# A change to a kernel

A Trainium2 kernel in raw Bass. Each change is traced through the code before it is run; then its result is given, and at the end why.

## The inputs

The reference program's inputs, by name, type and shape:

~~~text
L0_attn_x: float32 [8, 512, 128]
L0_attn_Wq: float32 [128, 128]
L0_attn_bq: float32 [128]
L0_attn_Wk: float32 [128, 128]
L0_attn_bk: float32 [128]
L0_attn_Wv: float32 [128, 128]
L0_attn_bv: float32 [128]
L0_attn_Wo: float32 [128, 128]
L0_attn_bo: float32 [128]
L0_attn_Wpk: float32 [128, 128]
L0_attn_bpk: float32 [128]
L0_attn_Wpq: float32 [128, 128]
L0_attn_bpq: float32 [128]
L0_attn_rel_emb: float32 [128, 128]
L0_ffn_W_r: float32 [128, 128]
L0_ffn_W_k: float32 [128, 128]
L0_ffn_W_v: float32 [128, 128]
L0_ffn_mu_r: float32 [128]
L0_ffn_mu_k: float32 [128]
L1_attn_Wq: float32 [128, 128]
L1_attn_Wk: float32 [128, 128]
L1_attn_Wv: float32 [128, 128]
L1_attn_u: float32 [16, 8]
L1_attn_v: float32 [16, 8]
L1_attn_Wo: float32 [128, 128]
L1_attn_bo: float32 [128]
L1_ffn_w1_w: float32 [512, 128]
L1_ffn_w1_s: float32 [512]
L1_ffn_w2_w: float32 [512, 128]
L1_ffn_w2_s: float32 [512]
L1_ffn_h1_w: float32 [512, 512]
L1_ffn_h1_s: float32 [512]
L1_ffn_h2_w: float32 [512, 512]
L1_ffn_h2_s: float32 [512]
L1_ffn_w3_w: float32 [128, 512]
L1_ffn_w3_s: float32 [128]
~~~

## The kernel

This version passes the check below. Parts that the changes do not touch are left out, as marked.

~~~python
from contextlib import ExitStack
import concourse.bass as bass
from concourse import mybir
F32 = mybir.dt.float32
BF16 = mybir.dt.bfloat16
U32 = mybir.dt.uint32
ALU = mybir.AluOpType
ACT = mybir.ActivationFunctionType
AX = mybir.AxisListType
B, T, C = 8, 512, 128
H = 16
DH = C // H
NT = T // 128
NHEAD = B * H
SPAN = 64
REL = 2 * SPAN
HID = 512
KH = HID // 128
EPS = 1e-5
Q_PART = [0, 0, 0, 1, 1, 2]
K_PART = [0, 1, 2, 0, 1, 0]
NTERM = len(Q_PART)
TERM_RUNS = [(0, 3, 0), (3, 2, 1), (5, 1, 2)]
# ... lines 24 to 27 left out
KHI, KLO, QLO, QHI = range(4)
GROUP = 4
NG = NHEAD // GROUP
# ... lines 31 to 37 left out
VC = DH + 1
VW = 32
BASE = 32
SCALE = {0: (3 * DH) ** -0.5, 1: DH ** -0.5}
def build(nc, t):
    top = ExitStack()
    with top:
        sems, held = {}, ExitStack()
        def sem(name):
            if name not in sems:
                sems[name] = held.enter_context(nc.semaphore(name))
            return sems[name]
        def start_phase():
            with nc.Block() as block:
                @block.sync
                def _(sp):
                    for handle in sems.values():
                        sp.sem_inc(handle, BASE)
        def end_phase():
            with nc.Block() as block:
                @block.sync
                def _(sp):
                    for handle in sems.values():
                        sp.sem_clear(handle)
            held.close()
            sems.clear()
        bank = [top.enter_context(nc.psum_tensor(f"bank{i}", [128, 512], F32)) for i in range(8)]
        def dram(name, shape, dt):
            return nc.dram_tensor(name, shape, dt, kind="Internal").ap()
        stack = {0: dram("stack0", [B, NTERM, C, 4, T], BF16), 1: dram("stack1", [B, NTERM, C, 4, T], BF16)}
        consts = dram("consts", [H, R0 - SR, 4, T], BF16)
        values = dram("values", [NG, 128, GROUP * NT * VC], F32)
# ... lines 70 to 75 stand in the diff
            with ExitStack() as ctx:
                def sb(name, shape, dt=F32):
                    return ctx.enter_context(nc.sbuf_tensor(name, shape, dt))
                wpk, wpq, relt = sb("wpk", [C, C]), sb("wpq", [C, C]), sb("relt", [C, REL])
                cols = sb("cols", [C, 4])
                sc = sb("sc", [C, 2])
                negblock = sb("negblock", [C, H])
                pk, pq = sb("pk", [C, REL]), sb("pq", [C, REL])
                d = sb("d", [C, 2, REL])
                e = sb("e", [C, REL + 1])
                e1 = sb("e1", [C, REL + 1])
                kc = sb("kc", [H, REL + T])
                parts = [sb(f"dp{i}", [C, 2, REL], BF16) for i in range(3)]
                kparts = [sb(f"kp{i}", [H, REL + T], BF16) for i in range(3)]
                rest, krest = sb("rest", [C, 2, REL]), sb("krest", [H, REL + T])
                ones, zeros = sb("ones", [SR, T], BF16), sb("zeros", [128, T], BF16)
                zf = sb("zf", [128, REL])
                bias = sb("bias", [C, 4])
                s_in, s_ps, s_pk, s_col, s_d = (sem(n) for n in ("tab_in", "tab_ps", "tab_pk", "tab_col", "tab_d"))
                s_e, s_kps, s_kc, s_part, s_out = (sem(n) for n in ("tab_e", "tab_kps", "tab_kc", "tab_part", "tab_out"))
                s_fill = sem("tab_fill")
                start_phase()
                with nc.Block() as block:
                    @block.sync
                    def _(sp):
                        for dst, src in ((wpk, t["WpkT"]), (wpq, t["WpqT"]), (relt, t["relT"]), (negblock, t["negblock"])):
                            sp.dma_start(dst[:, :], src).then_inc(s_in, 16)
                        for i, n in enumerate(("bq", "bk", "bpk", "bpq")):
                            sp.dma_start(cols[:, i:i + 1], t[n]).then_inc(s_in, 16)
                        sp.wait_ge(s_fill, BASE + 3)
                        zeros_of = lambda many, width: bass.AP(zf[:, :].tensor, 0, [[REL, 128], [0, many], [1, width]])
                        for at in (0, SPAN + T):
                            sp.dma_start(shear_a[:, :, at:at + SPAN].rearrange("s p c -> p s c"), zeros_of(4, SPAN)).then_inc(s_out, 16)
                        rows_b = shear_b.rearrange("s (n p) c -> p (s n) c", p=128)
                        for at in (0, 2 * REL):
                            sp.dma_start(rows_b[:, :, at:at + REL], zeros_of(4 * NT, REL)).then_inc(s_out, 16)
# ... lines 112 to 116 left out
                        for i in range(3):
                            sp.dma_start(table[:, SR + i, 0:REL], kparts[i][:, 0:REL]).then_inc(s_out, 16)
                            sp.dma_start(table[:, SR + i, REL:2 * REL], zeros[0:H, 0:REL]).then_inc(s_out, 16)
# ... lines 120 to 127 left out
                    def _(pe):
                        pe.wait_ge(s_in, BASE + 16 * 8)
                        pe.matmul(bank[0][:, 0:REL], wpk[:, :], relt[:, :], start=True, stop=True).then_inc(s_ps, 1)
                        pe.matmul(bank[1][:, 0:REL], wpq[:, :], relt[:, :], start=True, stop=True).then_inc(s_ps, 1)
                        pe.wait_ge(s_e, BASE + 4)
                        pe.matmul(bank[2][0:H, 0:REL + 1], negblock[:, :], e[:, :], start=True, stop=True).then_inc(s_kps, 1)
                    @block.scalar
                    def _(act):
                        act.wait_ge(s_in, BASE + 16 * 8)
                        nc.scalar.activation(sc[:, 0:1], cols[:, 0:1], ACT.Identity, scale=SCALE[0]).then_inc(s_col, 1)
                        nc.scalar.activation(sc[:, 1:2], cols[:, 3:4], ACT.Identity, scale=SCALE[0]).then_inc(s_col, 1)
                        act.wait_ge(s_ps, BASE + 2)
                        nc.scalar.activation(pk[:, :], bank[0][:, 0:REL], ACT.Identity, bias=cols[:, 2:3]).then_inc(s_pk, 1)
                        act.wait_ge(s_col, BASE + 2)
                        nc.scalar.activation(pq[:, :], bank[1][:, 0:REL], ACT.Identity, bias=sc[:, 1:2], scale=SCALE[0]).then_inc(s_pk, 1)
                    @block.vector
                    def _(v):
# ... lines 145 to 178 left out
                wq, wk, wv = sb("wq", [C, C]), sb("wk", [C, C]), sb("wv", [C, C])
# ... lines 180 to 243 left out
                    def _(act):
                        with act.Fori(0, B // 2) as i:
                            for p in range(2):
                                b = 2 * i + p
                                act.wait_ge(p_ps, BASE + 2 * b + 2)
                                act.wait_ge(p_rest, BASE + b - 1)
                                for arr, src, scale in ((QLO, 0, SCALE[0]), (QHI, 0, SCALE[0]), (KLO, 1, 1.0), (KHI, 1, 1.0)):
                                    last = nc.scalar.activation(full[p][:, arr, :], bank[3 * p + src][:, :], ACT.Identity,
                                                                bias=bias[:, arr:arr + 1], scale=scale)
                                last.then_inc(p_full, 1)
                                act.wait_ge(p_full, BASE + b + 1)
                                act.wait_ge(p_out[p], BASE + 16 * n_out * i)
                                nc.scalar.copy(part[p][:, 0, :, :], full[p][:, :, :]).then_inc(p_hi, 1)
# ... lines 257 to 278 left out
        def attention_phase(layer):
# ... lines 280 to 284 left out
            with ExitStack() as ctx:
                def sb(name, shape, dt=F32):
                    return ctx.enter_context(nc.sbuf_tensor(f"a{layer}_{name}", shape, dt))
                def s(name):
                    return sem(f"a{layer}_{name}")
# ... lines 290 to 296 left out
                ident = sb("ident", [128, 128])
# ... lines 298 to 408 left out
                with nc.Block() as block:
# ... lines 410 to 618 left out
                    def exp_tile(act, h, n):
# ... lines 620 to 622 left out
                        score, _ = tile_banks(h, n)
                        nc.scalar.activation(prob[h.slot % 2][:, n, :], score[:, :], ACT.Exp,
                                             bias=negmax[h.slot % 2][:, n:n + 1]).then_inc(exped, 1)
                    def copy_turned(act, h, k):
# ... lines 627 to 629 left out
                        nc.scalar.copy(probt[h.slot][:, k, :], turned_bank[k][:, :]).then_inc(copied, 1)
                    def group_out(act, h):
                        act.wait_ge(pv_mm, BASE + 16 * (h.use(GROUP) + 1))
                        act.wait_ge(out_written, BASE + 16 * h.use(GROUP))
                        nc.scalar.copy(outs[:, :], cbank[:, :]).then_inc(out_copied, 1)
                    def corr_out(act, h):
                        act.wait_ge(corr_mm, BASE + h.n + 1)
                        act.wait_ge(b_written, BASE + 16 * (h.n - 1))
                        nc.scalar.copy(corr[h.slot % 2][:, :, :], corr_bank[:, :].rearrange("p (n r) -> p n r", n=NT)).then_inc(corr_copied, 1)
                    @block.scalar
                    def _(act):
# ... lines 641 to 645 left out
                        def scalar_step(i, j, left, weighed=True):
                            own = Head(i, j)
                            for k in range(NT):
                                if left >= (k + EXP_AHEAD) // NT:
                                    exp_tile(act, *ahead(i, j, k, EXP_AHEAD))
                                copy_turned(act, own, k)
                                if k == 1 and weighed and j % GROUP == GROUP - 1:
                                    group_out(act, Head(i, j - j % GROUP - GROUP))
                            if rel and left >= CORR_AHEAD:
                                corr_out(act, Head(i, j + CORR_AHEAD))
                        for j in range(FIRST):
                            scalar_step(0, j, NHEAD, weighed=False)
                        with act.Fori(0, loops) as i:
                            for j in range(unroll):
                                scalar_step(i, FIRST + j, NHEAD)
# ... lines 661 to 666 stand in the diff
                def sb(name, shape, dt=F32):
                    return ctx.enter_context(nc.sbuf_tensor(f"d{layer}_{name}", shape, dt))
                def s(name):
                    return sem(f"d{layer}_{name}")
                loads = []
                N_FIRST = 3
                def const(name, shape, src, dt=F32):
                    tile = sb(name, shape, dt)
                    loads.append((tile, src))
                    return tile
                ident = const("ident", [128, 128], t["ident"])
                wo = const("wo", [C, C], t["WoT"] if first else t["Wo"])
                bo = const("bo", [128, C], (t["bo"] if first else t["bo1"]).partition_broadcast(128))
                if first:
                    w_r, w_k, w_v = (const(n, [C, C], t[n]) for n in ("W_rT", "W_kT", "W_vT"))
                    mu = const("mu", [C, 2], t["mu"])
                    wq, wqs, wk, wv = (const(n, [C, C], t[n]) for n in ("Wq", "Wq_swap", "Wk", "Wv"))
                    uv = const("uv", [C, 3], t["uv"])
                    trig = const("trig", [C, 4, T], t["trig"])
                    uvs = sb("uvs", [C, 3])
                    xt1 = sb("xt1", [C, 1 + T])
                    delta, xr, xk = sb("delta", [C, T]), sb("xr", [C, T]), sb("xk", [C, T])
                    kr, kact, gate = sb("kr", [C, T]), sb("kact", [C, T]), sb("gate", [128, NT, C])
                    x2 = sb("x2", [128, NT, C])
                    xt2 = sb("xt2", [C, T])
                    full = sb("full", [C, 4, T])
                    qv = sb("qv", [C, 2, T])
                    rot = sb("rot", [C, 4, T])
                    left = sb("left", [C, 4, T])
                    part = sb("part", [C, 3, 4 * T + 2], BF16)
                    vt = sb("vt", [128, H, NT, VC])
                else:
# ... lines 699 to 703 left out
                    xt1 = sb("xt1", [C, 1 + T])
                    silu, ha, hb, hc = (sb(n, [128, KH, T]) for n in ("silu", "ha", "hb", "hc"))
                    x2 = sb("x2", [128, NT, C])
                head_t, sums, head_n = sb("head_t", [C, T]), sb("sums", [C, T]), sb("head_n", [C, T])
                xin, xb, pre1, pre2, x1 = (sb(n, [128, NT, C]) for n in ("xin", "xb", "pre1", "pre2", "x1"))
                x1n = x1 if first else sb("x1n", [128, NT, C])
                stats, mv = sb("stats", [128, NT, 6]), sb("mv", [128, 2, NT, 2])
                veps, rstd, half = sb("veps", [128, NT]), sb("rstd", [128, 2, NT]), sb("half", [128, NT])
                drop = sb("drop", [128, NT, C])
                c_in, late_in, ready, held_off = s("c_in"), s("late_in"), s("ready"), s("held_off")
# ... lines 714 to 764 left out
                with nc.Block() as block:
# ... lines 766 to 786 left out
                        def write_stacks(b):
                            own = bass.ts(b, H)
                            hold(e["vt"], b + 1)
                            sp.dma_start(values[bass.ts(b, H // GROUP)].rearrange("g p c -> p g c"),
                                         vt[:, :, :, :].rearrange("p (g h) n c -> p g (h n c)", h=GROUP)).then_inc(e["vt_written"], 16)
                            hold(e["lo"], b + 1)
                            for first_term, n, q in TERM_RUNS:
                                dst = stack[1][b, first_term:first_term + n].rearrange("j c a t -> c j a t")
                                sp.dma_start(dst[:, :, 0, :], part[:, 0:n, 0:T]).then_inc(e["written"], 16)
                                for a, at in ((1, T), (2, 2 * T), (3, 3 * T + 1)):
                                    same = bass.AP(part[:, :, :].tensor, q * (4 * T + 2) + at, [[3 * (4 * T + 2), C], [0, n], [1, T]])
                                    sp.dma_start(dst[:, :, a, :], same).then_inc(e["written"], 16)
# ... lines 799 to 818 left out
                        def out_product(b):
                            pe.wait_ge(e["normed"], BASE + b + 1)
                            if first:
                                pe.wait_ge(e["sig"], BASE + b)
                            by_token(pe, out_bank, head_n, wo[:, :], e["out_mm"])
# ... lines 824 to 853 left out
                        def hidden(b, m, dst, w, src, ready, event):
                            for k in range(KH):
                                if m == 0:
                                    pe.wait_ge(ready, BASE + KH * b + k + 1)
                                last = pe.matmul(dst[:, :], w[:, k, 128 * m:128 * m + 128], src[:, k, :], start=(k == 0), stop=(k == KH - 1))
                            last.then_inc(event, 1)
# ... lines 860 to 966 left out
                    def _(v):
                        def normalise(b):
                            v.wait_ge(e["head_in"], BASE + 32 * b + 32)
                            v.reciprocal(sums[:, :], sums[:, :]).then_inc(e["recip"], 1)
                            v.wait_ge(e["recip"], BASE + b + 1)
                            v.tensor_tensor(head_n[:, :], head_t[:, :], sums[:, :], ALU.mult).then_inc(e["normed"], 1)
                            v.wait_ge(e["x_in"], BASE + 16 * b + 16)
                            for n in range(NT):
                                last = v.tensor_tensor(xb[:, n, :], xin[:, n, :], bo[:, :], ALU.add)
                            last.then_inc(e["biased"], 1)
                        def residual1(b):
                            v.wait_ge(e["biased"], BASE + b + 1)
                            v.wait_ge(e["out_mm"], BASE + b + 1)
                            v.tensor_tensor(pre1[:, :, :], out_bank[:, :].rearrange("p (n c) -> p n c", n=NT), xb[:, :, :],
                                            ALU.add).then_inc(e["summed"], 1)
                            v.wait_ge(e["summed"], BASE + b + 1)
                            statistics(v, b, pre1, 1)
# ... lines 984 to 993 left out
                            v.tensor_scalar(kr[:, :], ffn_k_bank[:, :], 0.0, None, ALU.max).then_inc(e["kr"], 1)
# ... lines 995 to 1009 left out
                        def rows2(b):
                            v.wait_ge(e["f_stored"], BASE + 16 * b)
                            rows(v, b, pre2, x2, 2)
# ... lines 1013 to 1017 left out
                        def step0(b, more, load):
# ... lines 1019 to 1021 left out
                            v.wait_ge(e["v_mm"], BASE + b + 1)
# ... lines 1023 to 1026 left out
                            last.then_inc(e["vt"], 1)
                            v.wait_ge(e["qk"], BASE + b + 1)
                            v.tensor_tensor(rot[:, 0, :], qv[:, 0, :], trig[:, 0, :], ALU.mult)
                            v.tensor_tensor(rot[:, 2, :], qv[:, 0, :], trig[:, 2, :], ALU.mult).then_inc(e["r2"], 1)
# ... lines 1031 to 1035 left out
                            v.tensor_tensor(full[:, 3, :], rot[:, 2, :], rot[:, 3, :], ALU.add).then_inc(e["rot"], 1)
# ... lines 1037 to 1041 left out
                            v.tensor_tensor(lf, flat, part[:, 0, 0:4 * T], ALU.subtract).then_inc(e["left"], 1)
                            if more:
                                relu(b + 1)
                            v.wait_ge(e["left"], BASE + b + 1)
                            v.tensor_copy(part[:, 1, 0:4 * T], lf).then_inc(e["mid"], 1)
                            v.wait_ge(e["mid"], BASE + b + 1)
                            v.tensor_tensor(part[:, 2, 0:4 * T], lf, part[:, 1, 0:4 * T], ALU.subtract).then_inc(e["lo"], 1)
# ... lines 1049 to 1051 left out
                        def step1(b, more, load):
                            for m in range(KH):
                                v.wait_ge(e["w2_mm"], BASE + KH * b + m + 1)
                                v.wait_ge(e["silu"], BASE + KH * b + m + 1)
                                v.scalar_tensor_tensor(out=ha[:, m, :], in0=bank[4 + m][:, :], scalar=fs[:, 1, m:m + 1],
                                                       in1=silu[:, m, :], op0=ALU.mult, op1=ALU.mult).then_inc(e["ha"], 1)
                            if more:
                                normalise(b + 1)
                                residual1(b + 1)
                                rows(v, b + 1, pre1, x1n, 1)
                            residual2(b)
                            if more:
                                keep_rows1(b + 1)
                            rows2(b)
                        if first:
                            v.memset(xt1[:, 0:1], 0.0).then_inc(fill, 1)
                            v.memset(vt[:, :, :, DH:VC], 1.0).then_inc(fill, 1)
                            for i in range(3):
                                v.memset(part[:, i, 4 * T:4 * T + 2], 0.0).then_inc(fill, 1)
                            v.wait_ge(fill, BASE + 5)
                        v.wait_ge(c_in, BASE + 16 * N_FIRST)
                        normalise(0)
                        residual1(0)
                        rows(v, 0, pre1, x1n, 1)
                        v.wait_ge(late_in, BASE + 16 * (len(loads) - N_FIRST))
                        keep_rows1(0)
                        if first:
                            token_mix(0)
                            relu(0)
                            residual2(0)
                            rows2(0)
                        steps(v, step0 if first else step1)
        tables_phase()
# ... lines 1085 to 1091 stand in the diff
        dense_phase(1)
def _tables(np):
    k = np.arange(T, dtype=np.float64)
    freq = (1.0 / np.float32(10000.0) ** (np.arange(0, DH, 2, dtype=np.float32) / np.float32(DH))).astype(np.float64)
    sin, cos = (lambda p: np.sin(p[None, :] * freq[:, None])), (lambda p: np.cos(p[None, :] * freq[:, None]))
    own = [np.concatenate([sin(p), sin(p)]) for p in (k, k + T)]
    swap = [np.concatenate([cos(p), -cos(p)]) for p in (k, k + T)]
    trig = np.stack([own[0], swap[0], own[1], swap[1]], 1)
    key = np.concatenate([cos(k), sin(k)]).astype(np.float32)
    bits = []
    left = key.copy()
    for _ in range(3):
        u = left.view(np.uint32)
        r = ((u + np.uint32(0x7FFF) + ((u >> 16) & 1)) >> 16).astype(np.uint32)
        bits.append(r.astype(np.uint16))
        left = left - (r << 16).astype(np.uint32).view(np.float32)
    p, c = np.arange(128)[:, None], np.arange(128)[None, :]
    block = -(np.arange(C)[:, None] // DH == np.arange(H)[None, :]).astype(np.float32)
    return {
        "ident": np.eye(128, dtype=np.float32), "mask0": (c >= p).astype(np.uint32), "mask1": (c >= p + 2).astype(np.uint32),
        "negblock": block, "trig": np.ascontiguousarray(np.tile(trig, (H, 1, 1)).astype(np.float32)),
        "poskey": np.concatenate([bits[i] for i in K_PART]),
    }
def kernel(**inputs):
# ... lines 1116 to 1120 left out
    swap = (np.arange(C) // DH) * DH + (np.arange(C) + DH // 2) % DH
# ... lines 1122 to 1154 left out
~~~

## The check

Each version is built for the chip and then run in the instruction-level simulator with its race detector on. The run must end, and the outputs must be finite and agree with the reference within bounds. A version can fail by a data race, a semaphore race, a deadlock, NaN or inf, wrong values, a read of memory that it has not written, or a refusal by the build. The simulator fills memory that was never written with NaN and refuses most reads of bytes that still belong to an earlier tile. The race detector takes semaphore waits and drains, with what follows from them, as order. Queue order serves between TensorE's matmuls and transposes, except in the row-tile case below; on another engine it does not order a compute instruction's write after an earlier compute instruction's read, whatever the distance. It also counts as data races, when nothing orders them, two engines on one PSUM bank and 32-partition quadrant, reads included; two matmuls from different row tiles of one tiling mode into one bank and quadrant; and two Pool instructions in which different Q7 cores both read or both write the same 16 partitions, the cores being counted from each operand's start partition. A wait on an engine's compute instruction covers its earlier compute instructions. Most reads of SBUF or PSUM bytes last written under another tensor's name are refused, padding included.

## Change 1, to the kernel above

~~~diff
--- before.py
+++ after.py
@@ -70,6 +70,7 @@
         table = dram("table", [H, R0, 2 * REL], BF16)
         heads_out = dram("heads_out", [NHEAD, VW, T], F32)
         resid = dram("resid", [B, T, C], F32)
+        inverse = dram("inverse", [NHEAD, T], F32)
         shear_a = dram("shear_a", [4, 128, PITCH_A], F32)
         shear_b = dram("shear_b", [4, T, PITCH_B], F32)
         def tables_phase():
@@ -661,6 +662,415 @@
                         for j in range(last):
                             scalar_step(loops, FIRST + j, last - 1 - j)
                         group_out(act, Head(loops, FIRST + last - GROUP))
+        def mixing_phase():
+            with ExitStack() as ctx:
+                def sb(name, shape, dt=F32):
+                    return ctx.enter_context(nc.sbuf_tensor(f"m_{name}", shape, dt))
+                def pair(name, shape, dt=F32):
+                    return [sb(f"{name}{i}", shape, dt) for i in range(2)]
+                def s(name):
+                    return sem(f"m_{name}")
+                ident, wo, bo = sb("ident", [128, 128]), sb("wo", [C, C]), sb("bo", [128, C])
+                w_r, w_k, w_v = (sb(n, [C, C]) for n in ("w_r", "w_k", "w_v"))
+                wq, wqs, wk, wv = (sb(n, [C, C]) for n in ("wq", "wqs", "wk", "wv"))
+                mu, uv, uvs = sb("mu", [C, 2]), sb("uv", [C, 3]), sb("uvs", [C, 3])
+                trig = sb("trig", [C, 4, T])
+                w_now, w_old = sb("w_now", [C, 2, C]), sb("w_old", [C, 2, C])
+                sums, inv = sb("sums", [128, B, T // 8]), sb("inv", [128, B, T // 8])
+                head_t, scale_t, xin = pair("head_t", [C, T]), pair("scale_t", [C, T]), pair("xin", [128, NT, C])
+                head_n, xb = sb("head_n", [C, T]), sb("xb", [128, NT, C])
+                pre1, pre2, drop = (sb(n, [128, NT, C]) for n in ("pre1", "pre2", "drop"))
+                x1, x2 = pair("x1", [128, NT, C]), pair("x2", [128, NT, C])
+                stats, mv = sb("stats", [128, 2, NT, 6]), sb("mv", [128, 2, NT, 2])
+                rstd, shift, half = sb("rstd", [128, 2, NT]), sb("shift", [128, 2, NT]), sb("half", [128, NT])
+                veps, minus = sb("veps", [128, 2, NT]), sb("minus", [128, 2, NT])
+                xt1, xt2 = sb("xt1", [C, 1 + T]), sb("xt2", [C, T])
+                kr, kact, gate = sb("kr", [C, T]), sb("kact", [C, T]), sb("gate", [128, NT, C])
+                qv, rot = sb("qv", [C, 2, T]), sb("rot", [C, 4, T])
+                full, part = pair("full", [C, 4 * T]), pair("part", [C, 3, 4 * T + 2], BF16)
+                left, vt = sb("left", [C, 4 * T]), pair("vt", [128, H, NT, VC])
+                HALF = 2 * T
+                first_in, mix_in, const_in, sum_in, inv_out = (s(n) for n in ("first_in", "mix_in", "const_in", "sum_in", "inv_out"))
+                inverted, uvs_set, blank, weighted, half_set = (s(n) for n in ("inverted", "uvs_set", "blank", "weighted", "half_set"))
+                head_in, scale_in, x_in = ([s(f"{n}{i}") for i in range(2)] for n in ("head_in", "scale_in", "x_in"))
+                normed, biased, out_mm, summed1, summed2 = (s(n) for n in ("normed", "biased", "out_mm", "summed1", "summed2"))
+                stat1, aggr1, veps1, rstd1, shift1, row1, flip1_mm, turn1 = (s(n) for n in ("stat1", "aggr1", "veps1", "rstd1", "shift1", "row1", "flip1_mm", "turn1"))
+                stat2, aggr2, veps2, rstd2, shift2, row2, flip2_mm, turn2 = (s(n) for n in ("stat2", "aggr2", "veps2", "rstd2", "shift2", "row2", "flip2_mm", "turn2"))
+                k_mm, r_mm, kv_mm, relu_done, squared, gate_set, gated = (
+                    s(n) for n in ("k_mm", "r_mm", "kv_mm", "relu_done", "squared", "gate_set", "gated"))
+                q_mm, qs_mm, key_mm, v_mm = (s(n) for n in ("q_mm", "qs_mm", "key_mm", "v_mm"))
+                q_out, qs_out, key_out, v_out = (s(n) for n in ("q_out", "qs_out", "key_out", "v_out"))
+                spun, rotated, hi_set, rest, mid_set, lo_set = (s(n) for n in ("spun", "rotated", "hi_set", "rest", "mid_set", "lo_set"))
+                stored, v_written, stack_written = ([s(f"{n}{i}") for i in range(2)] for n in ("stored", "v_written", "stack_written"))
+                N_STACK = 4 * len(TERM_RUNS)
+                q_bank, qs_bank, k_bank, v_bank, ffn_k_bank, flip2_bank, out_bank, flip1_bank = bank
+                gate_bank, kv_bank = out_bank, flip1_bank
+                def stages(i):
+                    return (b if 0 <= b < B else None for b in (i + 2, i + 1, i, i - 1))
+                STEPS = range(-2, B + 1)
+                start_phase()
+                with nc.Block() as block:
+                    @block.sync
+                    def _(sp):
+                        def load_sums(b0, b1):
+                            for b in range(b0, b1):
+                                one = bass.AP(heads_out.tensor, b * H * VW * T + DH * T, [[VW * T, H], [T // 8, 8], [1, T // 8]])
+                                sp.dma_start(sums[:, b, :], one).then_inc(sum_in, 16)
+                        def store_inverse(b0, b1):
+                            dst = bass.AP(inverse.tensor, b0 * H * T, [[T // 8, 128], [H * T, b1 - b0], [1, T // 8]])
+                            sp.dma_start(dst, inv[:, b0:b1, :]).then_inc(inv_out, 16)
+                        def load_head(b):
+                            sp.wait_ge(normed, BASE + b - 1)
+                            sp.dma_start(head_t[b % 2][:, :], heads_out[bass.ts(b, H), 0:DH, :]).then_inc(head_in[b % 2], 16)
+                        def load_scale(b):
+                            rep = bass.AP(inverse.tensor, b * H * T, [[T, H], [0, DH], [1, T]])
+                            sp.dma_start(scale_t[b % 2][:, :], rep).then_inc(scale_in[b % 2], 16)
+                        def load_x(b):
+                            sp.wait_ge(biased, BASE + b - 1)
+                            sp.dma_start(xin[b % 2][:, :, :], t["x"][b].rearrange("(n p) c -> p n c", p=128)).then_inc(x_in[b % 2], 16)
+                        def write_values(b):
+                            sp.wait_ge(v_out, BASE + b + 1)
+                            sp.dma_start(values[bass.ts(b, H // GROUP)].rearrange("g p c -> p g c"),
+                                         vt[b % 2][:, :, :, :].rearrange("p (g h) n c -> p g (h n c)", h=GROUP)).then_inc(v_written[b % 2], 16)
+                        def write_stacks(b):
+                            sp.wait_ge(lo_set, BASE + 2 * b + 2)
+                            for first_term, n, q in TERM_RUNS:
+                                dst = stack[1][b, first_term:first_term + n].rearrange("j c a t -> c j a t")
+                                sp.dma_start(dst[:, :, 0, :], part[b % 2][:, 0:n, 0:T]).then_inc(stack_written[b % 2], 16)
+                                for a, at in ((1, T), (2, 2 * T), (3, 3 * T + 1)):
+                                    same = bass.AP(part[b % 2][:, :, :].tensor, q * (4 * T + 2) + at, [[3 * (4 * T + 2), C], [0, n], [1, T]])
+                                    sp.dma_start(dst[:, :, a, :], same).then_inc(stack_written[b % 2], 16)
+                        def store_rows(b):
+                            sp.wait_ge(row2, BASE + b + 1)
+                            sp.dma_start(resid[b].rearrange("(n p) c -> p n c", p=128), x2[b % 2][:, :, :]).then_inc(stored[b % 2], 16)
+                        load_sums(0, 1)
+                        for dst, src in ((wo, t["WoT"]), (bo, t["bo"].partition_broadcast(128)), (ident, t["ident"])):
+                            sp.dma_start(dst[:, :], src).then_inc(first_in, 16)
+                        load_head(0)
+                        load_x(0)
+                        sp.wait_ge(inverted, BASE + 1)
+                        store_inverse(0, 1)
+                        load_sums(1, B)
+                        sp.wait_ge(inv_out, BASE + 16)
+                        load_scale(0)
+                        for dst, src in ((w_r, t["W_rT"]), (w_k, t["W_kT"]), (mu, t["mu"])):
+                            sp.dma_start(dst[:, :], src).then_inc(mix_in, 16)
+                        for dst, src in ((w_v, t["W_vT"]), (wq, t["Wq"]), (wqs, t["Wq_swap"]),
+                                         (wk, t["Wk"]), (wv, t["Wv"]), (uv, t["uv"])):
+                            sp.dma_start(dst[:, :], src).then_inc(const_in, 16)
+                        sp.dma_start(trig[:, :, :], t["trig"]).then_inc(const_in, 16)
+                        load_head(1)
+                        load_x(1)
+                        sp.wait_ge(inverted, BASE + 2)
+                        store_inverse(1, B)
+                        sp.wait_ge(inv_out, BASE + 32)
+                        load_scale(1)
+                        for i in STEPS:
+                            a, m, p, tail = stages(i)
+                            if a is not None and a + 2 < B:
+                                load_head(a + 2)
+                                load_scale(a + 2)
+                                load_x(a + 2)
+                            if p is not None:
+                                write_values(p)
+                            if tail is not None:
+                                write_stacks(tail)
+                            if m is not None:
+                                store_rows(m)
+                        for k in range(2):
+                            sp.wait_ge(stored[k], BASE + 16 * (B // 2))
+                            sp.wait_ge(v_written[k], BASE + 16 * (B // 2))
+                            sp.wait_ge(stack_written[k], BASE + 16 * N_STACK * (B // 2))
+                    @block.tensor
+                    def _(pe):
+                        cols = [slice(128 * n, 128 * n + 128) for n in range(NT)]
+                        def out_product(b):
+                            pe.wait_ge(normed, BASE + b + 1)
+                            pe.wait_ge(gate_set, BASE + b)
+                            pe.wait_ge(summed1, BASE + b)
+                            for n in range(NT):
+                                last = pe.matmul(out_bank[:, cols[n]], head_n[:, cols[n]], wo[:, :], start=True, stop=True)
+                            last.then_inc(out_mm, 1)
+                        def flip_rows1(b):
+                            pe.wait_ge(row1, BASE + b + 1)
+                            pe.wait_ge(gated, BASE + b)
+                            for n in range(NT):
+                                last = pe.transpose(flip1_bank[:, cols[n]], x1[b % 2][:, n, :], ident[:, :])
+                            last.then_inc(flip1_mm, 1)
+                        def flip_rows2(b):
+                            pe.wait_ge(row2, BASE + b + 1)
+                            for n in range(NT):
+                                last = pe.transpose(flip2_bank[:, cols[n]], x2[b % 2][:, n, :], ident[:, :])
+                            last.then_inc(flip2_mm, 1)
+                        def hidden_product(b):
+                            pe.wait_ge(turn1, BASE + b + 1)
+                            pe.wait_ge(relu_done, BASE + b)
+                            pe.matmul(ffn_k_bank[:, :], w_now[:, 1, :], xt1[:, 1:1 + T], start=True, stop=False)
+                            pe.matmul(ffn_k_bank[:, :], w_old[:, 1, :], xt1[:, 0:T], start=False, stop=True).then_inc(k_mm, 1)
+                        def gate_product(b):
+                            pe.wait_ge(summed1, BASE + b + 1)
+                            for n in range(NT):
+                                pe.matmul(gate_bank[:, cols[n]], xt1[:, 1 + 128 * n:129 + 128 * n], w_now[:, 0, :], start=True, stop=False)
+                                last = pe.matmul(gate_bank[:, cols[n]], xt1[:, cols[n]], w_old[:, 0, :], start=False, stop=True)
+                            last.then_inc(r_mm, 1)
+                        def value_product(b):
+                            pe.wait_ge(squared, BASE + b + 1)
+                            for n in range(NT):
+                                last = pe.matmul(kv_bank[:, cols[n]], kact[:, cols[n]], w_v[:, :], start=True, stop=True)
+                            last.then_inc(kv_mm, 1)
+                        def queries(b):
+                            pe.wait_ge(turn2, BASE + b + 1)
+                            pe.wait_ge(q_out, BASE + b)
+                            pe.matmul(q_bank[:, :], wq[:, :], xt2[:, :], start=True, stop=True).then_inc(q_mm, 1)
+                            pe.wait_ge(qs_out, BASE + b)
+                            pe.matmul(qs_bank[:, :], wqs[:, :], xt2[:, :], start=True, stop=True).then_inc(qs_mm, 1)
+                        def keys(b):
+                            pe.wait_ge(key_out, BASE + b)
+                            pe.matmul(k_bank[:, :], wk[:, :], xt2[:, :], start=True, stop=True).then_inc(key_mm, 1)
+                        def head_values(b):
+                            pe.wait_ge(v_out, BASE + b)
+                            for n in range(NT):
+                                last = pe.matmul(v_bank[:, cols[n]], xt2[:, cols[n]], wv[:, :], start=True, stop=True)
+                            last.then_inc(v_mm, 1)
+                        pe.wait_ge(first_in, BASE + 48)
+                        for i in STEPS:
+                            a, m, p, tail = stages(i)
+                            if m == 0:
+                                pe.wait_ge(const_in, BASE + 112)
+                                pe.wait_ge(weighted, BASE + 4)
+                            if m is not None:
+                                hidden_product(m)
+                            if p is not None:
+                                queries(p)
+                            if m is not None:
+                                gate_product(m)
+                            if p is not None:
+                                keys(p)
+                            if m is not None:
+                                value_product(m)
+                            if p is not None:
+                                head_values(p)
+                            if a is not None:
+                                out_product(a)
+                            if m is not None:
+                                flip_rows2(m)
+                            if a is not None:
+                                flip_rows1(a)
+                    @block.scalar
+                    def _(act):
+                        def hidden(b):
+                            act.wait_ge(k_mm, BASE + b + 1)
+                            nc.scalar.activation(kr[:, :], ffn_k_bank[:, :], ACT.Relu).then_inc(relu_done, 1)
+                            act.wait_ge(relu_done, BASE + b + 1)
+                            act.wait_ge(kv_mm, BASE + b)
+                            nc.scalar.activation(kact[:, :], kr[:, :], ACT.Square).then_inc(squared, 1)
+                        def open_gate(b):
+                            act.wait_ge(r_mm, BASE + b + 1)
+                            act.wait_ge(gated, BASE + b)
+                            nc.scalar.activation(gate[:, :, :], gate_bank[:, :].rearrange("p (n c) -> p n c", n=NT),
+                                                 ACT.Sigmoid).then_inc(gate_set, 1)
+                        def queries_out(b):
+                            act.wait_ge(q_mm, BASE + b + 1)
+                            act.wait_ge(rotated, BASE + 2 * b)
+                            act.wait_ge(rest, BASE + 2 * b - 2)
+                            nc.scalar.activation(qv[:, 0, :], q_bank[:, :], ACT.Identity, bias=uvs[:, 1:2], scale=SCALE[1])
+                            nc.scalar.activation(full[b % 2][:, T:2 * T], q_bank[:, :], ACT.Identity, bias=uvs[:, 0:1],
+                                                 scale=SCALE[1]).then_inc(q_out, 1)
+                            act.wait_ge(qs_mm, BASE + b + 1)
+                            nc.scalar.activation(qv[:, 1, :], qs_bank[:, :], ACT.Identity, bias=uvs[:, 2:3], scale=SCALE[1]).then_inc(qs_out, 1)
+                        def keys_out(b):
+                            act.wait_ge(key_mm, BASE + b + 1)
+                            nc.scalar.copy(full[b % 2][:, 0:T], k_bank[:, :]).then_inc(key_out, 1)
+                        def values_out(b):
+                            act.wait_ge(v_mm, BASE + b + 1)
+                            act.wait_ge(v_written[b % 2], BASE + 16 * (b // 2))
+                            nc.scalar.copy(vt[b % 2][:, :, :, 0:DH].rearrange("p h n d -> p n h d"),
+                                           v_bank[:, :].rearrange("p (n h d) -> p n h d", n=NT, d=DH)).then_inc(v_out, 1)
+                        def high(b):
+                            act.wait_ge(q_out, BASE + b + 1)
+                            act.wait_ge(key_out, BASE + b + 1)
+                            act.wait_ge(stack_written[b % 2], BASE + 16 * N_STACK * (b // 2))
+                            for h in range(2):
+                                act.wait_ge(rotated, BASE + 2 * b + 2 * h)
+                                own = slice(HALF * h, HALF * h + HALF)
+                                nc.scalar.copy(part[b % 2][:, 0, own], full[b % 2][:, own]).then_inc(hi_set, 1)
+                        def middle(b, h):
+                            act.wait_ge(rest, BASE + 2 * b + h + 1)
+                            own = slice(HALF * h, HALF * h + HALF)
+                            nc.scalar.copy(part[b % 2][:, 1, own], left[:, own]).then_inc(mid_set, 1)
+                        def rows1(b):
+                            act.wait_ge(shift1, BASE + b + 1)
+                            act.wait_ge(summed2, BASE + b - 1)
+                            act.wait_ge(flip1_mm, BASE + b - 1)
+                            for n in range(NT):
+                                last = nc.scalar.activation(x1[b % 2][:, n, :], pre1[:, n, :], ACT.Identity, bias=shift[:, 0, n:n + 1],
+                                                            scale=rstd[:, 0, n:n + 1])
+                            last.then_inc(row1, 1)
+                        def rows2(b):
+                            act.wait_ge(shift2, BASE + b + 1)
+                            act.wait_ge(stored[b % 2], BASE + 16 * (b // 2))
+                            act.wait_ge(flip2_mm, BASE + b - 1)
+                            for n in range(NT):
+                                last = nc.scalar.activation(x2[b % 2][:, n, :], pre2[:, n, :], ACT.Identity, bias=shift[:, 1, n:n + 1],
+                                                            scale=rstd[:, 1, n:n + 1])
+                            last.then_inc(row2, 1)
+                        def turned1(b):
+                            act.wait_ge(flip1_mm, BASE + b + 1)
+                            act.wait_ge(r_mm, BASE + b)
+                            nc.scalar.copy(xt1[:, 1:1 + T], flip1_bank[:, :]).then_inc(turn1, 1)
+                        def turned2(b):
+                            act.wait_ge(flip2_mm, BASE + b + 1)
+                            act.wait_ge(v_mm, BASE + b)
+                            nc.scalar.copy(xt2[:, :], flip2_bank[:, :]).then_inc(turn2, 1)
+                        for i in STEPS:
+                            a, m, p, tail = stages(i)
+                            if tail is not None:
+                                middle(tail, 0)
+                            if m is not None:
+                                hidden(m)
+                            if tail is not None:
+                                middle(tail, 1)
+                            if p == 0:
+                                act.wait_ge(const_in, BASE + 112)
+                                nc.scalar.activation(uvs[:, :], uv[:, :], ACT.Identity, scale=SCALE[1]).then_inc(uvs_set, 1)
+                                act.wait_ge(uvs_set, BASE + 1)
+                            if p is not None:
+                                queries_out(p)
+                            if m is not None:
+                                open_gate(m)
+                            if p is not None:
+                                keys_out(p)
+                                values_out(p)
+                            if m is not None:
+                                rows2(m)
+                            if a is not None:
+                                rows1(a)
+                            if m is not None:
+                                turned2(m)
+                            if a is not None:
+                                turned1(a)
+                            if p is not None:
+                                high(p)
+                    @block.gpsimd
+                    def _(p):
+                        def scales(k, b, aggr, veps_set, rs, sh, used):
+                            p.wait_ge(aggr, BASE + b + 1)
+                            p.wait_ge(used, BASE + b)
+                            p.tensor_scalar(veps[:, k, :], mv[:, k, :, 1], EPS, None, ALU.add).then_inc(veps_set, 1)
+                            p.tensor_scalar(minus[:, k, :], mv[:, k, :, 0], -1.0, None, ALU.mult).then_inc(veps_set, 1)
+                            p.wait_ge(veps_set, BASE + 2 * b + 2)
+                            p.tensor_tensor(rstd[:, k, :], veps[:, k, :], half[:, :], ALU.pow).then_inc(rs, 1)
+                            p.wait_ge(rs, BASE + b + 1)
+                            p.tensor_tensor(shift[:, k, :], minus[:, k, :], rstd[:, k, :], ALU.mult).then_inc(sh, 1)
+                        p.memset(half[:, :], -0.5).then_inc(half_set, 1)
+                        p.wait_ge(half_set, BASE + 1)
+                        for i in STEPS:
+                            a, m, own, tail = stages(i)
+                            if m is not None:
+                                scales(1, m, aggr2, veps2, rstd2, shift2, row2)
+                            if a is not None:
+                                scales(0, a, aggr1, veps1, rstd1, shift1, row1)
+                    @block.vector
+                    def _(v):
+                        def invert(b0, b1):
+                            v.wait_ge(sum_in, BASE + 16 * b1)
+                            v.reciprocal(inv[:, b0:b1, :], sums[:, b0:b1, :]).then_inc(inverted, 1)
+                        def normalise(b):
+                            v.wait_ge(x_in[b % 2], BASE + 16 * (b // 2) + 16)
+                            v.wait_ge(summed1, BASE + b)
+                            v.tensor_tensor(xb[:, :, :], xin[b % 2][:, :, :], bass.AP(bo[:, :].tensor, 0, [[C, 128], [0, NT], [1, C]]),
+                                            ALU.add).then_inc(biased, 1)
+                            v.wait_ge(head_in[b % 2], BASE + 16 * (b // 2) + 16)
+                            v.wait_ge(scale_in[b % 2], BASE + 16 * (b // 2) + 16)
+                            v.wait_ge(out_mm, BASE + b)
+                            v.tensor_tensor(head_n[:, :], head_t[b % 2][:, :], scale_t[b % 2][:, :], ALU.mult).then_inc(normed, 1)
+                        def residual1(b):
+                            v.wait_ge(biased, BASE + b + 1)
+                            v.wait_ge(out_mm, BASE + b + 1)
+                            v.wait_ge(row1, BASE + b)
+                            v.tensor_tensor(pre1[:, :, :], out_bank[:, :].rearrange("p (n c) -> p n c", n=NT), xb[:, :, :],
+                                            ALU.add).then_inc(summed1, 1)
+                        def moments(k, src, b, ready, stat, aggr, scaled):
+                            v.wait_ge(ready, BASE + b + 1)
+                            for n in range(NT):
+                                last = v.bn_stats(stats[:, k, n, :], src[:, n, :])
+                            last.then_inc(stat, 1)
+                            v.wait_ge(stat, BASE + b + 1)
+                            v.wait_ge(scaled, BASE + b)
+                            for n in range(NT):
+                                last = v.bn_aggr(mv[:, k, n, :], stats[:, k, n, :])
+                            last.then_inc(aggr, 1)
+                        def gated_sum(b):
+                            v.wait_ge(gate_set, BASE + b + 1)
+                            v.wait_ge(kv_mm, BASE + b + 1)
+                            v.tensor_tensor(drop[:, :, :], kv_bank[:, :].rearrange("p (n c) -> p n c", n=NT), gate[:, :, :],
+                                            ALU.mult).then_inc(gated, 1)
+                        def residual2(b):
+                            v.wait_ge(gated, BASE + b + 1)
+                            v.wait_ge(row2, BASE + b)
+                            v.wait_ge(row1, BASE + b + 1)
+                            v.tensor_tensor(pre2[:, :, :], drop[:, :, :], x1[b % 2][:, :, :], ALU.add).then_inc(summed2, 1)
+                        def spin(b):
+                            v.wait_ge(q_out, BASE + b + 1)
+                            v.tensor_tensor(rot[:, 0, :], qv[:, 0, :], trig[:, 0, :], ALU.mult)
+                            v.tensor_tensor(rot[:, 2, :], qv[:, 0, :], trig[:, 2, :], ALU.mult)
+                            v.wait_ge(qs_out, BASE + b + 1)
+                            v.tensor_tensor(rot[:, 1, :], qv[:, 1, :], trig[:, 1, :], ALU.mult)
+                            v.tensor_tensor(rot[:, 3, :], qv[:, 1, :], trig[:, 3, :], ALU.mult).then_inc(spun, 1)
+                        def rotate(b):
+                            v.wait_ge(spun, BASE + b + 1)
+                            v.tensor_tensor(full[b % 2][:, 2 * T:3 * T], rot[:, 0, :], rot[:, 1, :], ALU.add).then_inc(rotated, 1)
+                            v.tensor_tensor(full[b % 2][:, 3 * T:4 * T], rot[:, 2, :], rot[:, 3, :], ALU.add).then_inc(rotated, 1)
+                        def remainder(b, h):
+                            v.wait_ge(hi_set, BASE + 2 * b + h + 1)
+                            v.wait_ge(lo_set, BASE + 2 * b)
+                            own = slice(HALF * h, HALF * h + HALF)
+                            v.tensor_tensor(left[:, own], full[b % 2][:, own], part[b % 2][:, 0, own], ALU.subtract).then_inc(rest, 1)
+                        def low(b, h):
+                            v.wait_ge(mid_set, BASE + 2 * b + h + 1)
+                            own = slice(HALF * h, HALF * h + HALF)
+                            v.tensor_tensor(part[b % 2][:, 2, own], left[:, own], part[b % 2][:, 1, own], ALU.subtract).then_inc(lo_set, 1)
+                        v.memset(xt1[:, 0:1], 0.0).then_inc(blank, 1)
+                        for i in range(2):
+                            v.memset(vt[i][:, :, :, DH:VC], 1.0).then_inc(blank, 1)
+                            for j in range(3):
+                                v.memset(part[i][:, j, 4 * T:4 * T + 2], 0.0).then_inc(blank, 1)
+                        v.wait_ge(blank, BASE + 9)
+                        invert(0, 1)
+                        v.wait_ge(first_in, BASE + 48)
+                        normalise(0)
+                        invert(1, B)
+                        for i in STEPS:
+                            a, m, p, tail = stages(i)
+                            if a == 0:
+                                v.wait_ge(mix_in, BASE + 48)
+                                for k, w in enumerate((w_r, w_k)):
+                                    v.tensor_scalar(w_now[:, k, :], w[:, :], mu[:, k:k + 1], None, ALU.mult).then_inc(weighted, 1)
+                                for k, w in enumerate((w_r, w_k)):
+                                    v.wait_ge(weighted, BASE + 2)
+                                    v.tensor_tensor(w_old[:, k, :], w[:, :], w_now[:, k, :], ALU.subtract).then_inc(weighted, 1)
+                            if tail is not None:
+                                for h in range(2):
+                                    remainder(tail, h)
+                                for h in range(2):
+                                    low(tail, h)
+                            if p is not None:
+                                if p == 0:
+                                    v.wait_ge(const_in, BASE + 112)
+                                spin(p)
+                            if m is not None:
+                                gated_sum(m)
+                                residual2(m)
+                            if a is not None:
+                                residual1(a)
+                            if m is not None:
+                                moments(1, pre2, m, summed2, stat2, aggr2, shift2)
+                            if a is not None:
+                                moments(0, pre1, a, summed1, stat1, aggr1, shift1)
+                            if p is not None:
+                                rotate(p)
+                            if a is not None and a + 1 < B:
+                                normalise(a + 1)
         def dense_phase(layer):
             first = layer == 0
             with ExitStack() as ctx:
@@ -1085,7 +1495,7 @@
         end_phase()
         attention_phase(0)
         end_phase()
-        dense_phase(0)
+        mixing_phase()
         end_phase()
         attention_phase(1)
         end_phase()
~~~

### Trace

1. Hunks in order.
- Hunk 1: new DRAM tensor `inverse` [128, 512] F32.
- Hunk 2: new `mixing_phase`, with its own SBUF tensors (`m_` names), all eight banks (`gate_bank` = `out_bank` = bank 6, `kv_bank` = `flip1_bank` = bank 7), 64 semaphores, and streams on all five engines. Step i runs four batches: a=i+2, m=i+1, p=i, tail=i-1, for i = -2..8.
- Hunk 3: `dense_phase(0)` becomes `mixing_phase()`.

2. Space. The large pieces per partition are `part` 2 x 12300, `full` 16384, `head_t`/`scale_t`/`xin` 12288, `qv`+`rot` 12288, `trig` 8192, `left` 8192, `x1`/`x2` 8192. With the rest the sum is 126,924 bytes, against about 208 KiB usable. The semaphores stay under the 256 on the core, of which some are reserved. Closed.

3. Start-up and DMA counts. `load_sums(0, 1)` gives `sum_in` 16 and `invert(0, 1)` waits for 16. Could the other seven loads help fill that 16? They are issued after `sp.wait_ge(inverted, BASE + 1)`, so no. `invert(1, B)` waits 128 = 8 x 16. `inv_out` reaches 16 and is waited for before the second store, then 32. `first_in` 3 x 16 = 48, `mix_in` 48, `const_in` 6 + `trig` = 7 x 16 = 112, all full totals. The Trainium skill (DMA page) says only the full count shows that data has landed; every wait here takes it. Parity semaphores: `load_head(2)` waits `normed` >= 1, after `normalise(0)` passed its `head_in[0]` wait, so one load per semaphore is in flight. `load_scale(2)` follows that same wait. Closed.

4. Inverse layout. Sums for batch b land with partition h*8+chunk, 64 values each, from row DH. `store_inverse` writes partition q at 64q + b*H*T, that is h*512 + chunk*64. `load_scale` reads `[[T, H], [0, DH], [1, T]]`, repeating head h on its 8 channels. Store 1..7 starts at H*T and does not touch the batch 0 bytes being read. The layout is right.

5. Bank 6. Sequence: `out_product(b)`, `residual1(b)` (DVE, `summed1`), `gate_product(b)` waits `summed1` >= b+1, `open_gate(b)` (ACT, `gate_set`), `out_product(b+1)` waits `gate_set` >= b+1. At b=0, 1 and 7 each user is held by the previous one. The gate's four column groups finish one by one, so a later `start=True` clears bits only of finished groups. No collision.

6. Bank 7. `flip1(b)` waits `gated` >= b; `turned1(b)` reads; `value_product(b)` waits `squared` b+1, an ACT instruction after `turned1(b)`; `gated_sum(b)` waits `kv_mm`. Ordered. Bank 5: `flip_rows2(b)` waits `row2` b+1, which ACT issues after `turned2(b-1)`; a wait covers earlier instructions. Banks 0 to 4 are guarded by `q_out`, `qs_out`, `key_out`, `v_out`, `relu_done`.

7. Same-engine write after read, where a queue is no order. Does `rotate(b)` overwrite `full[b % 2]` while `remainder(b-2)` reads it? DVE passed `low(b-2, 1)`, waiting `mid_set`; ACT's `middle` had waited `rest`. `high(b-2)` is covered by the `hi_set` waits. `queries_out(b)` waits `rest` >= 2b-2, exactly both halves of b-2.
- `rot`: `spin(b)` waits `q_out`, which ACT set after `rotated` >= 2b.
- `drop`: before `gated_sum(b)`, DVE waited `summed2` >= b in `moments(1, pre2, b-1, ...)`.
- `kr`: `hidden(b)` waits `k_mm`; PE had waited `squared` >= b earlier in its stream, so the earlier Square is done.
- `stats`: `residual1(b)` waited `row1` >= b, which descends from `aggr1` of b-1; likewise `row2`.
- `xb` waits `summed1` >= b; `head_n` waits `out_mm` >= b; `left` waits `lo_set` >= 2b.
Each closes by a wait.

8. Double buffers across engines. `x1`: `rows1(b)` waits `summed2` >= b-1 and `flip1_mm` >= b-1, both users of b-2. `x2`: `stored[b % 2]` >= 16*(b//2) and `flip2_mm` >= b-1. `vt`: `v_written`. `part`: 12 DMAs per batch, `N_STACK` = 12, and `high(b)` waits 192*(b//2). `xt1`: `turned1(b)` waits `r_mm` >= b, which covers the earlier hidden product. `xt2`: `v_mm` >= b, after all the products of b-1. Closed.

9. Pool. `scales` writes `veps`, `minus`, `rstd`, `shift` after `row` >= b, so ACT finished b-1. `veps_set` >= 2b+2 counts both increments. `bn_aggr(b)` waits `shift` >= b before rewriting `mv`. All operands are SBUF starting at partition 0, so no core reaches another's partitions. The `half` memset is waited on. The Trainium skill does not say whether Pool takes `ALU.pow`; the lines that used the old `half` tile are left out, a small residual doubt.

10. First writers. `xt1[:, 0:1]`, the ones in `vt` and the pads of `part` make `blank` 1 + 2*(1+3) = 9; DVE waits for 9. PE reads column 0 of `xt1` after `weighted` >= 4, which DVE sets later. The value and stack DMAs descend from those waits too. `w_old` waits for both `w_now`. `uvs` is waited on through `uvs_set`. ACT takes per-partition pointers as bias and scale, legal on that engine.

11. Deadlock, step -2: `residual1(0)` needs `out_mm` from `normalise(0)`; then moments, Pool, `rows1(0)`, `flip1(0)`, `turned1(0)`; `normalise(1)` needs loads issued before SP's loop. Closed.
Middle step i=3 (a=5, m=4, p=3, tail=2): DVE remainders need `high(2)` from step 2; ACT `hidden(4)` needs `k_mm`, first on PE; `queries_out(3)` feeds `spin(3)`; `open_gate(4)` feeds `out_product(5)`, which comes after `head_values(3)`; that gives `residual1(5)`, moments, Pool, `rows2(4)`, `flip2(4)`, `rows1(5)`, `flip1(5)`. `rotate(3)` precedes `high(3)`. SP's loads for a+2=7 wait `normed` >= 6, set in the previous step; its writes serve batches needed only a step or more later.
Last, i=8: only tail=7 runs, and the closing waits are 64, 64 and 768 above BASE, matching four batches per parity. No cycle.

12. Values. `w_now` = mu*W and `w_old` = W - `w_now` applied to the current and previous token give a token mix in the weights; relu, square, sigmoid gate and residual follow. The rotations use trig rows 0+1 and 2+3. `part` offsets T, 2T, 3T+1 match the earlier writer. The old mix and the columns of `mu` and `uv` are in lines left out, so exact agreement there cannot be read.

13. Weighing. No fault was found. The riskiest new access is `rotate` writing `full` without a wait of its own on its readers; `v.wait_ge(mid_set, BASE + 2 * b + h + 1)` in the earlier `low` closes it. The bank 6 and 7 sharing is closed by `gate_set`, `summed1`, `squared` and `gated`. The forecast is a pass, with doubt left for the unseen column conventions and Pool `pow`.

Verdict before the run: it passes the check (chance of passing: 86 in 100).

### Result

The version passed the check. It also gave the right result on a Trainium2 chip.

## Why change 1 passed

A near version failed with a data race:

~~~text
PsumBankConflict: PSUM bank conflict (core 0): Activation READ(bank6) and the earlier PE WRITE(bank6) both use PSUM bank 6, partitions 0-31, and nothing orders them: the earlier instruction is PE instruction #5197 and engine Activation is only synchronized with PE instructions through #5189.
Prior Instruction I-5249 :  PE Matmult out=[dt.float32@bank6_set+384:[[512, 128], [1, 128]]] in=[dt.float32@m_wo_set:[[128, 128], [1, 128]], dt.float32@m_head_n_set+384:[[512, 128], [1, 128]]] start_tensor_calc=True stop_tensor_calc=True tile_size=(128, 128) tile_position=(0, 0)  update:S[m_out_mm]++1
[cut]
~~~

From that version to this one:

~~~diff
--- before.py
+++ after.py
@@ -787,5 +787,5 @@
                         def out_product(b):
                             pe.wait_ge(normed, BASE + b + 1)
-                            pe.wait_ge(gate_set, BASE + b - 1)
+                            pe.wait_ge(gate_set, BASE + b)
                             pe.wait_ge(summed1, BASE + b)
                             for n in range(NT):
@@ -794,5 +794,5 @@
                         def flip_rows1(b):
                             pe.wait_ge(row1, BASE + b + 1)
-                            pe.wait_ge(gated, BASE + b - 1)
+                            pe.wait_ge(gated, BASE + b)
                             for n in range(NT):
                                 last = pe.transpose(flip1_bank[:, cols[n]], x1[b % 2][:, n, :], ident[:, :])
~~~

The weakest point is bank 6, written twice per batch, by `out_product` and by `gate_product` (as `gate_bank`), and then again by `out_product` for the next batch. In one step PE issues `gate_product(m)` and then `out_product(a)` with a = m + 1, while ACT still has to read the bank in `open_gate(m)`. Only `pe.wait_ge(gate_set, BASE + b)` holds the overwrite: for b = m + 1 it needs m + 1 increments, so `open_gate(m)` has finished. The neighbouring `summed1` wait covers `residual1(m)`, which comes before `gate_product(m)`, so it cannot stand in for it.

The near version had `BASE + b - 1`, one increment short. It lowered the `gated` wait of `flip_rows1` in the same way, but the message names only bank 6. Its message names an ACT read of bank 6 against the PE matmul on `m_wo_set` and `m_head_n_set+384` that increments `m_out_mm`: the last matmul of `out_product`. ACT was synchronized through #5189, likely the `r_mm` matmul. Four value products and four output products after it give #5197, which fits step i = -1, where p is None: likely `out_product(1)` against `open_gate(0)`.

The rule is in the message (same bank and partitions, unordered engines) and on the Trainium skill's PSUM page. The other users follow through `r_mm`, `out_mm` and `summed1`. No chip run of the near version is shown.

The trace in hindsight. The forecast was right. Step 5 decided it: it follows bank 6 from `out_product` through `residual1`, `gate_product` and `open_gate` and ends on `gate_set` >= b+1 for `out_product(b+1)`, one of the two waits that the near version weakened and the one that its message bears on. Recounted: 64 semaphores, 126,924 bytes, 9 `blank` increments, 112 for `const_in`, 12 stack DMAs and 768 at the end. Step 13 ranked `rotate` as the riskiest access, though it also named `gate_set`; the near run shows bank 6 breaking with one count less. Step 9 left Pool `ALU.pow` open, and step 12 rested on left-out lines for the columns of `mu` and `uv` and for the old mix. The simulator result settles both for the check, and the chip run for the chip.

To carry over. When a PSUM bank is shared in turn by several products across pipelined batches, count for each overwrite which batch's reader its wait covers; where no other wait covers the last reader, a wait one count low leaves it unordered.
